# A change to a kernel

A Trainium2 kernel in raw Bass. Each change is traced through the code before it is run; then its result is given, and at the end why.

## The inputs

From the reference program:

~~~python
kernel_name = 'mk_gnn_preln_d4_gnn_r32_5ce2f7'
~~~

The reference program's inputs, by name, type and shape:

~~~text
x: float32 [50000, 256]
src: int32 [50000]
dst: int32 [50000]
edge_attr_2: float32 [50000, 2]
edge_weight: float32 [50000]
L0_gnn_W: float32 [256, 256]
L0_gnn_b: float32 [256]
L0_gnn_mag_w: float32 [1, 256]
L0_gnn_mag_b: float32 [1]
L0_gnn_attn_w: float32 [1, 512]
L1_gnn_w_nbr: float32 [256, 256]
L1_gnn_w_own: float32 [256, 256]
L1_gnn_bias: float32 [256]
L2_gnn_W_s: float32 [256, 256]
L2_gnn_W_t: float32 [256, 256]
L2_gnn_W_attn: float32 [1, 256]
L2_gnn_W_fc: float32 [256, 256]
L2_gnn_b_fc: float32 [256]
L3_gnn_W_forward: float32 [64, 256]
L3_gnn_W_reverse: float32 [64, 256]
L3_gnn_attn_forward: float32 [1, 4, 64]
~~~

## The kernel

This version passes the check below. Parts that the changes do not touch are left out, as marked.

~~~python
from contextlib import ExitStack
import concourse.bass as bass
from concourse import mybir
ALU = mybir.AluOpType
# ... lines 5 to 10 stand in the diff
U = 8
R = 16
BANKS = 8
D = 256
FAR = 1e30
class Phase:
    def __init__(self, nc, name):
        self.nc, self.name, self.sems, self.ctx = nc, name, [], ExitStack()
    def sb(self, name, shape, dt=F32):
        return self.ctx.enter_context(self.nc.sbuf_tensor(f"{self.name}_{name}", shape, dt))
    def ps(self, name, shape, dt=F32):
        return self.ctx.enter_context(self.nc.psum_tensor(f"{self.name}_{name}", shape, dt))
    def sem(self, name):
        self.sems.append(self.nc.alloc_semaphore(f"{self.name}_{name}"))
        return self.sems[-1]
    def sem_per_slot(self, name, n=U):
        return [self.sem(f"{name}{j}") for j in range(n)]
    def close(self):
        self.nc.clear_and_free_semaphores(self.sems)
        self.nc.all_engine_barrier()
        self.ctx.close()
def peeled(engine, count, body):
    body(0, True)
    if count > 1:
        with engine.Fori(1, count) as i:
            body(i, False)
class Chain:
    def __init__(self, engine, sem):
        self.engine, self.sem, self.n = engine, sem, 0
    def __call__(self, instruction):
        self.n += 1
        instruction.then_inc(self.sem, 1)
        self.engine.wait_ge(self.sem, self.n)
def columns(t, c, n=1):
    return t[:, bass.ds(c, n)]
def constants(nc, k):
    ph = Phase(nc, "const")
    ramp_i = ph.sb("ramp_i", [P, k.TC], I32)
    filled, s_done = ph.sem("filled"), ph.sem("done")
    with nc.Block() as block:
        @block.gpsimd
        def _(pool):
            nc.gpsimd.memset(k.ones[:], 1.0).then_inc(filled, 1)
            nc.gpsimd.iota(ramp_i[:], pattern=[[1, k.TC]], base=0, channel_multiplier=0).then_inc(filled, 1)
            pool.wait_ge(filled, 2)
            nc.gpsimd.affine_select(out=k.ident[:], in_=k.ones[:], compare_op=ALU.is_equal, fill=0.0, base=0,
                                    pattern=[[-1, P]], channel_multiplier=1).then_inc(s_done, 1)
            nc.gpsimd.affine_select(out=k.before[:], in_=k.ones[:], compare_op=ALU.is_gt, fill=0.0, base=0,
                                    pattern=[[1, P]], channel_multiplier=-1).then_inc(s_done, 1)
        @block.vector
        def _(dve):
            nc.vector.memset(k.pos_i[:], 0).then_inc(s_done, 1)
            dve.wait_ge(filled, 2)
            nc.vector.tensor_copy(k.ramp[:], ramp_i[:]).then_inc(s_done, 1)
            dve.wait_ge(s_done, 4)
            nc.vector.tensor_copy(k.ident_bf[:], k.ident[:]).then_inc(s_done, 1)
    ph.close()
def load_edges(nc, k, a, rows):
    ph = Phase(nc, "load")
    E, TC, B = k.E, k.TC, k.TC // P
    raw_i = [ph.sb(f"raw_i{n}", [P, B, P], I32) for n in range(2)]
    raw = [ph.sb(f"raw{n}", [P, B, P]) for n in range(3)]
    pair = ph.sb("pair", [P, B, P, 2])
    row_form = ph.sb("row_form", [P, B, P, 5])
    prev_i, prev = ph.sb("prev_i", [P, B], I32), ph.sb("prev", [P, B])
    falls, most = ph.sb("falls", [P, B, P]), ph.sb("most", [P, 1])
    any_fall = ph.sb("any_fall", [1, 1])
    p_falls = ph.ps("p_falls", [P, 512])
    part = [ph.sb(f"part{n}", [P, B, P]) for n in range(2)]
    turned = [ph.ps(f"turned{n}", [P, B * P]) for n in range(5)]
    preset, landed, cast, turn, s_done = (ph.sem(n) for n in ("preset", "landed", "cast", "turn", "done"))
    step, summed, rows_made, rows_put = (ph.sem(n) for n in ("step", "summed", "rows_made", "rows_put"))
    full, rest = E // P, E % P
    def runs():
        for b in range(B):
            n = min(P, full - b * P)
            if n > 0:
                yield slice(0, n), b, slice(0, P), b * P * P, n, P
        if rest:
            yield slice(full % P, full % P + 1), full // P, slice(0, rest), full * P, 1, rest
    def before_runs():
        for b in range(B):
            lo, hi = max(1, b * P), min((b + 1) * P, -(-E // P))
            if hi > lo:
                yield slice(lo - b * P, hi - b * P), b, lo, hi
    n_landed = 64 * len(list(runs())) + 16 * len(list(before_runs()))
    with nc.Block() as block:
        @block.gpsimd
        def _(pool):
            nc.gpsimd.iota(prev_i[:], pattern=[[P * P, B]], base=-1, channel_multiplier=P).then_inc(preset, 1)
            for t in raw_i:
                nc.gpsimd.iota(t[:], pattern=[[P * P, B], [1, P]], base=0, channel_multiplier=P).then_inc(preset, 1)
        @block.sync
        def _(sp):
            sp.wait_ge(preset, 5)
            for at_rows, b, cols, at, n, w in runs():
                for field, t in ((a["src"], raw_i[0]), (a["dst"], raw_i[1]), (a["edge_weight"], raw[2])):
                    sp.dma_start(t[at_rows, b, cols], field[at:at + n * w].rearrange("(n w) -> n w", w=w)).then_inc(landed, 16)
                sp.dma_start(pair[at_rows, b, cols, :].rearrange("n w c -> n (w c)"),
                             a["edge_attr_2"][at:at + n * w, :].rearrange("(n w) c -> n (w c)", w=w)).then_inc(landed, 16)
            for at_rows, b, lo, hi in before_runs():
                sp.dma_start(prev_i[at_rows, b:b + 1],
                             a["dst"][(lo - 1) * P:(hi - 1) * P].rearrange("(n w) -> n w", w=P)[:, P - 1:P],
                             allow_slow_non_contiguous=True).then_inc(landed, 16)
            sp.wait_ge(rows_made, 5)
            for b in range(B):
                n = min(P, k.NT - b * P)
                sp.dma_start(rows[b * P * P:(b * P + n) * P, :].rearrange("(a p) f -> a (p f)", p=P),
                             row_form[0:n, b, :, :].rearrange("a p f -> a (p f)")).then_inc(rows_put, 16)
            sp.wait_ge(rows_put, 16 * B)
        @block.vector
        def _(dve):
            nc.vector.memset(raw[2][:], 0.0).then_inc(preset, 1)
            nc.vector.memset(pair[:], 0.0).then_inc(preset, 1)
            dve.wait_ge(landed, n_landed)
            for n in range(2):
                nc.vector.tensor_copy(raw[n][:], raw_i[n][:]).then_inc(cast, 1)
            for n in range(2):
                nc.vector.tensor_copy(part[n][:], pair[:, :, :, n]).then_inc(cast, 1)
            dve.wait_ge(cast, 4)
            for n, t in enumerate([raw[0], raw[1], raw[2], part[0], part[1]]):
                nc.vector.tensor_copy(row_form[:, :, :, n], t[:]).then_inc(rows_made, 1)
            chain = Chain(dve, step)
            chain(nc.vector.tensor_copy(prev[:], prev_i[:]))
            chain(nc.vector.tensor_tensor(falls[:, :, 0], prev[:], raw[1][:, :, 0], ALU.is_gt))
            chain(nc.vector.tensor_tensor(falls[:, :, 1:P], raw[1][:, :, 0:P - 1], raw[1][:, :, 1:P], ALU.is_gt))
            chain(nc.vector.tensor_reduce(most[:], falls[:].rearrange("p b q -> p (b q)"), AX.X, ALU.max))
            dve.wait_ge(summed, 1)
            chain(nc.vector.tensor_scalar(any_fall[:], p_falls[0:1, 0:1], 0.5, None, ALU.is_gt))
            chain(nc.vector.tensor_copy(k.unsorted[:], any_fall[:]))
            for n in range(5):
                dve.wait_ge(turn, n + 1)
                nc.vector.tensor_copy(k.fields[:, :, n], turned[n][:]).then_inc(s_done, 1)
# ... lines 144 to 154 left out
def rank_phase(nc, k, name, key, payload, width, target, only_if):
    ph = Phase(nc, name)
    NI, NT, NTH = k.NT // U, k.NT, k.NT
    key_i, part_i = ph.sb("key_i", [P, k.TC], I32), ph.sb("part_i", [P, k.TC], I32)
    high, low = ph.sb("high", [P, k.TC]), ph.sb("low", [P, k.TC])
    at_high = [ph.sb(f"at_high{n}", [P, NTH], BF16) for n in range(U)]
    at_low = [ph.sb(f"at_low{n}", [P, P], BF16) for n in range(U)]
# ... lines 162 to 164 left out
    starts = [ph.sb(f"starts{n}", [P, NTH]) for n in range(2)]
    counts, below, upto, zeros = (ph.sb(n, [P, NTH]) for n in ("counts", "below", "upto", "zeros"))
    picked = [ph.sb(f"picked{n}", [P, NTH], BF16) for n in range(2)]
# ... lines 168 to 171 left out
    p_count = p_same[0][:, 0:NTH]
# ... lines 173 to 182 left out
    def hots(i, j, first, which, sem_low, sem_high, mm):
        t = i * U + j
        nc.vector.tensor_scalar(at_low[j][:], k.ramp[:, 0:P], columns(low, t), None, ALU.is_equal).then_inc(sem_low, 1)
        nc.vector.tensor_scalar(at_high[j][:], k.ramp[:, 0:NTH], columns(high, t), None, ALU.is_equal).then_inc(sem_high, 1)
    with nc.Block() as block:
        @block.vector
        def _(dve):
            with engaged(dve):
# ... lines 191 to 194 left out
                chain(nc.vector.tensor_copy(high[:], part_i[:]))
# ... lines 196 to 207 left out
                chain(nc.vector.tensor_copy(below[:], p_rank[0][:, 0:NTH]))
                chain(nc.vector.tensor_tensor_scan(upto[:], p_rank[1][:, 0:NTH], zeros[:], 0.0, ALU.add, ALU.add))
                chain(nc.vector.tensor_tensor(below[:], below[:], upto[:], ALU.add))
                chain(nc.vector.tensor_tensor(starts[0][:], below[:], p_rank[1][:, 0:NTH], ALU.subtract))
                dve.sem_inc(prefix, 1)
                def tiles(i, first):
# ... lines 214 to 220 left out
                    for j in range(U):
# ... lines 222 to 230 left out
                        nc.vector.tensor_tensor(starts[(j + 1) % 2][:], starts[j % 2][:], p_add[j % 2][:, 0:NTH],
# ... lines 232 to 238 left out
                        nc.vector.tensor_tensor_reduce(picked[j % 2][:], at_high[j][:], p_rank[j % 2][:, 0:NTH], 1.0, 0.0,
# ... lines 240 to 246 left out
        def _(pe):
            with engaged(pe):
                def histogram(i, first):
                    for j in range(U):
                        pe.wait_ge(hist_hot, (i * U + j + 1) * 2)
                        nc.tensor.matmul(p_count, at_low[j][:], at_high[j][:], start=first and j == 0, stop=False,
# ... lines 253 to 255 left out
                nc.tensor.matmul(p_rank[0][:, 0:NTH], k.before[:], counts[:], start=True, stop=True)
                nc.tensor.matmul(p_rank[1][:, 0:NTH], k.ones[:], counts[:], start=True, stop=True).then_inc(prefix_mm, 1)
                def tiles(i, first):
                    def head(j):
# ... lines 260 to 263 left out
                        nc.tensor.transpose(p_turn[j % 2][:, 0:P], at_low[j][:], k.ident_bf[:]).then_inc(turned, 1)
                    head(0)
                    for j in range(U):
# ... lines 267 to 279 left out
                        nc.tensor.matmul(p_add[j % 2][:, 0:NTH], at_low[j][:], at_high[j][:], start=True,
# ... lines 281 to 285 left out
                        nc.tensor.matmul(p_rank[j % 2][:, 0:NTH], low_t[j % 2][:], starts[j % 2][:], start=True, stop=False)
                        pe.wait_ge(masked, t + 1)
                        nc.tensor.matmul(p_rank[j % 2][:, 0:NTH], earlier[j % 2][:], at_high[j][:], start=False,
# ... lines 289 to 300 left out
                        nc.scalar.copy(low_tb[j % 2][:], p_turn[j % 2][:, 0:P]).then_inc(copied, 1)
                        nc.scalar.copy(low_t[j % 2][:], p_turn[j % 2][:, 0:P]).then_inc(copied, 1)
                        if not first:
                            act.wait_ge(stored[j], i * 16)
                        nc.scalar.copy(row[:, j, :], payload(t)).then_inc(row_ready, 1)
                peeled(act, NI, tiles)
        @block.gpsimd
        def _(pool):
            with engaged(pool):
                def tiles(i, first):
                    for j in range(U):
                        t = i * U + j
                        pool.wait_ge(index_ready, t + 1)
                        pool.sem_inc(turn_pool, 1)
                        pool.wait_ge(row_ready, t + 1)
                        pool.sem_inc(turn_pool, 1)
                        nc.gpsimd.indirect_dma_start(target, bass.IndirectOffsetOnAxis(rank_i[:, j:j + 1], 0), row[:, j, :],
                                                     None, bounds_check=k.NP - 1, oob_is_err=False).then_inc(stored[j], 16)
                peeled(pool, NI, tiles)
                for j in range(U):
                    pool.wait_ge(stored[j], NI * 16)
    ph.close()
def rank_sources(nc, k, pos_out, ends, score):
    ph = Phase(nc, "rank_src")
    NT, NTH, BLOCKS, FOUR, TWO = k.NT, k.NT, k.NT // U, 4, 2 * U
    key_i, part_i = ph.sb("key_i", [P, k.TC], I32), ph.sb("part_i", [P, k.TC], I32)
    high, low = ph.sb("high", [P, k.TC]), ph.sb("low", [P, k.TC])
    at_low = ph.sb("at_low", [P, NT, P], BF16)
    at_high = [ph.sb(f"at_high{n}", [P, NTH], BF16) for n in range(U)]
    low_t = [ph.sb(f"low_t{n}", [P, P]) for n in range(U)]
    low_tb = [ph.sb(f"low_tb{n}", [P, P], BF16) for n in range(FOUR)]
    earlier = [ph.sb(f"earlier{n}", [P, P], BF16) for n in range(FOUR)]
    starts = [ph.sb(f"starts{n}", [P, NTH]) for n in range(FOUR)]
    counts, below, upto, zeros = (ph.sb(n, [P, NTH]) for n in ("counts", "below", "upto", "zeros"))
    picked = [ph.sb(f"picked{n}", [P, NTH], BF16) for n in range(2)]
    rank_f = ph.sb("rank_f", [P, U])
    take_src, take_dst = ph.sb("take_src", [P, TWO], I32), ph.sb("take_dst", [P, TWO], I32)
    of_src, of_dst = ph.sb("of_src", [P, TWO, 2]), ph.sb("of_dst", [P, TWO, 2])
    p_run = ph.ps("run", [P, 512])
    p_turn = [ph.ps(f"turn{n}", [P, 1024], BF16) for n in range(2)]
    p_same = [ph.ps(f"same{n}", [P, 512]) for n in range(2)]
    p_rank = [ph.ps(f"rank{n}", [P, 512]) for n in range(2)]
    digits, hist_low, hist_high, hist_mm = ph.sem("digits"), ph.sem("hist_low"), ph.sem("hist_high"), ph.sem("hist_mm")
    prefix, prefix_mm, high_hot = ph.sem("prefix"), ph.sem("prefix_mm"), ph.sem("high_hot")
    turned, copied_b, copied, same, masked = (ph.sem(n) for n in ("turned", "copied_b", "copied", "same", "masked"))
    ranked, added, snapped, picked_n, rank_kept = (ph.sem(n) for n in ("ranked", "added", "snapped", "picked_n", "rank_kept"))
    indexed, scored, turn_pool = ph.sem("indexed"), ph.sem("scored"), ph.sem("turn_pool")
    got = ph.sem_per_slot("got", 2)
    def after(engine, sem, count):
        if not isinstance(count, int) or count > 0:
            engine.wait_ge(sem, count)
    def walk(engine, stages):
        deepest = max(lag for lag, _ in stages)
        def tile(i, j):
            for lag, stage in stages:
                t = i * U + j - lag
                if isinstance(t, int) and not 0 <= t < NT:
                    continue
                stage(t, (j - lag) % U)
        for c in range(2 * U):
            tile(c // U, c % U)
        with engine.Fori(2, BLOCKS) as i:
            for j in range(U):
                tile(i, j)
        for j in range(deepest):
            tile(BLOCKS, j)
    with nc.Block() as block:
        @block.vector
        def _(dve):
            chain = Chain(dve, digits)
            chain(nc.vector.memset(zeros[:], 0.0))
            chain(nc.vector.tensor_copy(key_i[:], k.fields[:, :, 0]))
            chain(nc.vector.tensor_scalar(part_i[:], key_i[:], 7, None, ALU.logical_shift_right))
            chain(nc.vector.tensor_copy(high[:], part_i[:]))
# ... lines 375 to 384 stand in the diff
                hot_high(t, j, hist_high)
            walk(dve, [(0, histogram)])
            dve.wait_ge(hist_mm, NT)
            chain(nc.vector.tensor_copy(counts[:], p_run[:, 0:NTH]))
            dve.wait_ge(prefix_mm, 1)
            chain(nc.vector.tensor_copy(below[:], p_rank[0][:, 0:NTH]))
            chain(nc.vector.tensor_tensor_scan(upto[:], p_rank[1][:, 0:NTH], zeros[:], 0.0, ALU.add, ALU.add))
            chain(nc.vector.tensor_tensor(below[:], below[:], upto[:], ALU.add))
            chain(nc.vector.tensor_tensor(p_run[:, 0:NTH], below[:], p_rank[1][:, 0:NTH], ALU.subtract))
            dve.sem_inc(prefix, 1)
            def head(t, j):
                after(dve, ranked, t - U + 1)
                after(dve, added, t - U + 1)
                after(dve, picked_n, t - U + 1)
                hot_high(t, j, high_hot)
            def before_in_tile(t, j):
                dve.wait_ge(same, t + 1)
                after(dve, ranked, t - FOUR + 1)
                nc.vector.tensor_tensor(earlier[j % FOUR][:], p_same[j % 2][:, 0:P], k.before[:],
                                        ALU.mult).then_inc(masked, 1)
            def pick(t, j):
                dve.wait_ge(ranked, t + 1)
                dve.wait_ge(high_hot, t + 1)
                after(dve, picked_n, t - 1)
                if j == 0 and not (isinstance(t, int) and t < U):
                    dve.wait_ge(rank_kept, t // U if isinstance(t, int) else (t >> 3))
                nc.vector.tensor_tensor_reduce(picked[j % 2][:], at_high[j][:], p_rank[j % 2][:, 0:NTH], 1.0, 0.0,
                                               ALU.mult, ALU.add, rank_f[:, j:j + 1]).then_inc(picked_n, 1)
                if j == U - 1:
                    dve.wait_ge(picked_n, t + 1)
                    nc.vector.tensor_copy(columns(pos_out, t - U + 1, U), rank_f[:]).then_inc(rank_kept, 1)
            walk(dve, [(0, head), (2, before_in_tile), (4, pick)])
        @block.tensor
        def _(pe):
            def histogram(t, j):
                pe.wait_ge(hist_low, t + 1)
                pe.wait_ge(hist_high, t + 1)
                nc.tensor.matmul(p_run[:, 0:NTH], at_low[:, bass.ds(t, 1), :].rearrange("p o f -> p (o f)"), at_high[j][:],
                                 start=isinstance(t, int) and t == 0, stop=False, skip_group_check=True).then_inc(hist_mm, 1)
            walk(pe, [(0, histogram)])
            pe.wait_ge(digits, 7)
            nc.tensor.matmul(p_rank[0][:, 0:NTH], k.before[:], counts[:], start=True, stop=True)
            nc.tensor.matmul(p_rank[1][:, 0:NTH], k.ones[:], counts[:], start=True, stop=True).then_inc(prefix_mm, 1)
            pe.wait_ge(prefix, 1)
            def add(t, j):
                pe.wait_ge(high_hot, t + 1)
                pe.wait_ge(snapped, t + 1)
                nc.tensor.matmul(p_run[:, 0:NTH], at_low[:, bass.ds(t, 1), :].rearrange("p o f -> p (o f)"), at_high[j][:],
                                 start=False, stop=False, skip_group_check=True).then_inc(added, 1)
            def turn(t, j):
                after(pe, copied, t - 1)
                nc.tensor.transpose(p_turn[j % 2][:, 0:P],
                                    at_low[:, bass.ds(t, 1), :].rearrange("p o f -> p (o f)"), k.ident_bf[:]).then_inc(turned, 1)
            def match(t, j):
                pe.wait_ge(copied_b, t + 1)
                after(pe, masked, t - 1)
                nc.tensor.matmul(p_same[j % 2][:, 0:P], low_tb[j % FOUR][:], low_tb[j % FOUR][:],
                                 start=True, stop=True, skip_group_check=True).then_inc(same, 1)
            def rank(t, j):
                pe.wait_ge(copied, t + 1)
                pe.wait_ge(snapped, t + 1)
                after(pe, picked_n, t - 1)
                nc.tensor.matmul(p_rank[j % 2][:, 0:NTH], low_t[j][:], starts[j % FOUR][:], start=True, stop=False)
                pe.wait_ge(masked, t + 1)
                pe.wait_ge(high_hot, t + 1)
                nc.tensor.matmul(p_rank[j % 2][:, 0:NTH], earlier[j % FOUR][:], at_high[j][:], start=False,
                                 stop=True).then_inc(ranked, 1)
            walk(pe, [(2, add), (0, turn), (1, match), (3, rank)])
        @block.scalar
        def _(act):
            act.wait_ge(prefix, 1)
            def snap(t, j):
                after(act, added, t)
                after(act, ranked, t - FOUR + 1)
                nc.scalar.copy(starts[j % FOUR][:], p_run[:, 0:NTH]).then_inc(snapped, 1)
# ... lines 460 to 467 left out
        def _(pool):
            def block_of(i, half, uses):
                at = half * U
                nc.gpsimd.tensor_copy(take_src[:, at:at + U], columns(k.src_i, i * U, U)).then_inc(indexed, 1)
                nc.gpsimd.tensor_copy(take_dst[:, at:at + U], columns(k.dst_i, i * U, U)).then_inc(indexed, 1)
                pool.wait_ge(indexed, 2 * (i + 1))
                pool.sem_inc(turn_pool, 1)
                for j in range(at, at + U):
                    nc.gpsimd.indirect_dma_start(of_src[:, j, :], None, ends,
                                                 bass.IndirectOffsetOnAxis(take_src[:, j:j + 1], 0)).then_inc(got[half], 16)
                    nc.gpsimd.indirect_dma_start(of_dst[:, j, :], None, ends,
                                                 bass.IndirectOffsetOnAxis(take_dst[:, j:j + 1], 0)).then_inc(got[half], 16)
            def join(i, half, uses):
                at = half * U
                pool.wait_ge(got[half], 16 * 2 * U * uses)
                nc.gpsimd.tensor_tensor(columns(score, i * U, U), of_src[:, at:at + U, 0], of_dst[:, at:at + U, 1],
# ... lines 484 to 500 left out
def segments(nc, k, name, keys, rows, width, same_prev, same_next, whole, field=0):
# ... lines 502 to 507 left out
    preset, landed, s_done = ph.sem("preset"), ph.sem("landed"), ph.sem("done")
# ... lines 509 to 513 left out
    with nc.Block() as block:
# ... lines 515 to 530 left out
        def _(dve):
# ... lines 532 to 536 left out
            for out, a0, a1 in ((same_prev[:, :, 1:width], key[:, :, 1:width], key[:, :, 0:last]),
# ... lines 538 to 541 left out
                nc.vector.tensor_tensor(out, a0, a1, ALU.is_equal).then_inc(s_done, 1)
# ... lines 543 to 614 left out
def sorted_edges(nc, k, sorted_rows, dst_keys):
    ph = Phase(nc, "sorted")
    B, NT = k.TC // P, k.NT
# ... lines 618 to 620 left out
    preset, landed, split, turn, s_done, kept = (ph.sem(n) for n in ("preset", "landed", "split", "turn", "done", "kept"))
    with nc.Block() as block:
# ... lines 623 to 636 left out
        def _(dve):
# ... lines 638 to 641 left out
            for n in range(5):
                dve.wait_ge(turn, n + 1)
                nc.vector.tensor_copy(k.fields[:, :, n], turned[n][:]).then_inc(s_done, 1)
# ... lines 645 to 652 left out
def edge_columns(nc, k):
    ph = Phase(nc, "columns")
# ... lines 655 to 674 left out
def group_rows(table, base, n=ROWS):
    return table[bass.ds(base, n), :].rearrange("(p g) f -> p g f", g=G)
# ... lines 677 to 710 left out
def tile_rows(table, base, n=G):
    return table[bass.ds(base, n * P), :].rearrange("(g p) f -> p g f", p=P)
def plan(nc, k, dst_row, tables):
    ph = Phase(nc, "plan")
    NT, B, K = k.NT, k.TC // P, k.K
# ... lines 716 to 718 left out
    high_i, high = ph.sb("high_i", [P, B], I32), ph.sb("high", [P, B])
    passed = [ph.sb(f"passed{b}", [P, k.TC]) for b in range(B)]
# ... lines 721 to 734 left out
    with nc.Block() as block:
# ... lines 736 to 749 left out
        def _(dve):
# ... lines 751 to 756 left out
            chain(nc.vector.tensor_copy(high[:], high_i[:]))
            chain(nc.vector.tensor_scalar(last_col[:], tile[:], float(NT), FAR, ALU.is_ge, ALU.mult))
            chain(nc.vector.tensor_tensor(high[:], high[:], last_col[:], ALU.add))
            for b in range(B):
                chain(nc.vector.tensor_scalar(passed[b][:], wide[:, 0:k.TC], high[:, b:b + 1], None, ALU.is_ge))
# ... lines 762 to 776 left out
            for b in range(B):
                chain(nc.vector.tensor_scalar(onehot[b][:], k.edge_tile[:], tile[:, b:b + 1], None, ALU.is_equal))
# ... lines 779 to 824 left out
def by_step(nc, k, name, rows, out):
    ph = Phase(nc, name)
    B, HALF = k.TC // P, (k.K + 1) // 2
# ... lines 828 to 830 left out
    counted, cast, hot, spread_n, s_done = (ph.sem(n) for n in ("counted", "cast", "hot", "spread", "done"))
    with nc.Block() as block:
# ... lines 833 to 836 left out
        def _(dve):
# ... lines 838 to 840 left out
            for b in range(B):
                nc.vector.tensor_scalar(onehot[b][:], k.edge_tile[:], tile[:, b:b + 1], None, ALU.is_equal).then_inc(hot, 1)
            for n in range(2):
                dve.wait_ge(spread_n, n + 1)
                nc.vector.tensor_copy(out[:, n * HALF:(n + 1) * HALF], p_out[n][:, 0:HALF]).then_inc(s_done, 1)
# ... lines 846 to 854 left out
def merge(nc, k, name, base, out, table=None, weight=None, heads=None):
    ph = Phase(nc, name)
    NT, K, NI, LAG = k.NT, k.K, k.NT // U, 4
# ... lines 858 to 872 left out
    def addresses(engine, table, at, n):
        return nc.values_load_multi_w_load_instructions(table[0:1, bass.ds(at, n)], engines=[engine.engine], min_val=0,
                                                        max_val=R * D - D, skip_runtime_bounds_check_because=small)[1]
    def counts(engine, table, at, n):
        values = nc.values_load_multi_w_load_instructions(table[0:1, bass.ds(at, n)], engines=[engine.engine])[1]
# ... lines 878 to 883 left out
    with nc.Block() as block:
# ... lines 885 to 899 left out
        def _(dve):
            def go(i, first, n):
                for j in range(n):
# ... lines 903 to 905 left out
                    if weight is None:
                        ins = nc.vector.tensor_scalar(mask[j][:], k.ramp[:, 0:P], columns(k.dst_at, s), None, ALU.is_equal)
                    else:
                        ins = nc.vector.tensor_scalar(mask[j][:], k.ramp[:, 0:P], columns(k.dst_at, s), columns(weight, s),
                                                      ALU.is_equal, ALU.mult)
# ... lines 911 to 913 left out
        def _(pe):
            for g in range(BANKS):
                nc.tensor.matmul(banks[:, g * 512:g * 512 + D], k.ident[:], k.ramp[:, 0:D], start=True, stop=True
                                 ).then_inc(opened, 1)
            pe.wait_ge(planned, 64)
            def go(i, first, n):
                at = addresses(pe, places, i * (2 * U), 2 * n)
                for j in range(n):
# ... lines 922 to 924 left out
                    nc.tensor.matmul(banks[:, bass.ds(nc.s_assert_within(
                        at[2 * j + 1], 0, (BANKS - 1) * 512, skip_runtime_bounds_check_because=small), D)], mask[j][:], rows[:, bass.ds(at[2 * j], D)],
# ... lines 927 to 980 left out
        def _(pool):
            pool.wait_ge(planned, 64)
            def block(c, i, j, first):
                t = i * R + j
                if table is not None:
                    nc.gpsimd.tensor_copy(take_i[:, j:j + LAG], columns(k.src_i, t, LAG)).then_inc(indexed, 1)
# ... lines 987 to 1000 left out
                for n in range(LAG):
                    nc.gpsimd.indirect_dma_start(rows[:, (j + n) * D:(j + n + 1) * D], None, table,
                                                 bass.IndirectOffsetOnAxis(take_i[:, j + n:j + n + 1], 0)
# ... lines 1004 to 1023 left out
def shares_by_edge(nc, k, shares, out):
    ph = Phase(nc, "share_in")
    NI = k.NT // U
# ... lines 1027 to 1030 left out
    with nc.Block() as block:
        @block.gpsimd
        def _(pool):
            def tiles(i, first):
                for j in range(U):
                    t = i * U + j
                    if j % HALF == 0:
# ... lines 1038 to 1040 left out
                        nc.gpsimd.tensor_copy(take_i[:, j:j + HALF], columns(k.pos_i, t, HALF)).then_inc(indexed, 1)
                        pool.wait_ge(indexed, 2 * i + j // HALF + 1)
                        pool.sem_inc(turn_pool, 1)
                    nc.gpsimd.indirect_dma_start(got[:, j:j + 1], None, shares,
                                                 bass.IndirectOffsetOnAxis(take_i[:, j:j + 1], 0)).then_inc(got_in[j], 16)
            peeled(pool, NI, tiles)
        @block.vector
        def _(dve):
            def tiles(i, first):
                for j in range(U):
                    dve.wait_ge(got_in[j], 16 * (i + 1))
                    if j % HALF == HALF - 1:
                        nc.vector.tensor_copy(columns(out, i * U + j - HALF + 1, HALF), got[:, j - HALF + 1:j + 1]).then_inc(copied, 1)
# ... lines 1054 to 1356 left out
def score_pass(nc, k, name, layer, table_src, table_dst=None, out=None, put=None, messages=None):
    ph = Phase(nc, name)
    NI, LAG = k.NT // U, 4
# ... lines 1360 to 1368 left out
    with nc.Block() as block:
        @block.scalar
        def _(act):
            def index(t, j, late):
# ... lines 1373 to 1376 left out
                nc.scalar.copy(take_a[:, j:j + 1], columns(k.src_i, t)).then_inc(indexed, 1)
                if b is not None:
                    nc.scalar.copy(take_b[:, j:j + 1], columns(k.dst_i, t)).then_inc(indexed, 1)
# ... lines 1380 to 1390 left out
        def _(pool):
            def store(t, j):
                pool.wait_ge(scored, t + 1)
                pool.sem_inc(turn_pool, 1)
                nc.gpsimd.indirect_dma_start(put, bass.IndirectOffsetOnAxis(pos_i[:, j:j + 1], 0), score[:, j, :],
                                             None, bounds_check=k.NP - 1, oob_is_err=False).then_inc(put_s[j], 16)
            def tiles(i, first):
                for j in range(U):
# ... lines 1399 to 1404 left out
                    nc.gpsimd.indirect_dma_start(a[j][:], None, table_src,
                                                 bass.IndirectOffsetOnAxis(take_a[:, j:j + 1], 0)).then_inc(got_a[j], 16)
                    if b is not None:
                        nc.gpsimd.indirect_dma_start(b[j][:], None, table_dst,
                                                     bass.IndirectOffsetOnAxis(take_b[:, j:j + 1], 0)).then_inc(got_b[j], 16)
# ... lines 1410 to 1418 left out
        def _(dve):
            def tiles(i, first):
                for j in range(U):
# ... lines 1422 to 1427 left out
                    if layer == 2:
# ... lines 1429 to 1432 left out
                        nc.vector.tensor_copy(pos_i[:, j:j + 1], columns(k.pos_i, t))
                        nc.vector.tensor_copy(score[:, j, 1:2], k.fields[:, bass.ds(t, 1), 0])
                        nc.vector.tensor_tensor_reduce(z0[:], z1[:], k.attn[:], 1.0, 0.0, ALU.mult, ALU.add,
                                                       score[:, j, 0:1]).then_inc(scored, 1)
                    else:
                        fwd, rev = k.fields[:, bass.ds(t, 1), 3], k.fields[:, bass.ds(t, 1), 4]
                        nc.vector.tensor_scalar(z0[:, 0:64], a[j][:, 64:128], rev, None, ALU.mult)
                        s(nc.vector.tensor_scalar(z0[:, 64:68], a[j][:, 132:136], rev, None, ALU.mult))
                        nc.vector.scalar_tensor_tensor(messages[:, bass.ds(t, 1), 0:64].rearrange("p o f -> p (o f)"),
                                                       a[j][:, 0:64], fwd, z0[:, 0:64], ALU.mult, ALU.add)
                        s(nc.vector.scalar_tensor_tensor(z1[:, 0:4], a[j][:, 128:132], fwd, z0[:, 64:68], ALU.mult, ALU.add))
                        s(nc.vector.scalar_tensor_tensor(out[:, bass.ds(t, 1), :].rearrange("p o f -> p (o f)"),
# ... lines 1445 to 1449 left out
def to_rows(nc, k, name, cols, rows):
    ph = Phase(nc, name)
    p = ph.ps("p", [P, k.TC])
    turned, s_done = ph.sem("turned"), ph.sem("done")
    with nc.Block() as block:
        @block.tensor
        def _(pe):
            for b in range(k.TC // P):
# ... lines 1458 to 1460 left out
        def _(dve):
            dve.wait_ge(turned, 1)
            nc.vector.tensor_copy(rows[:].rearrange("p b q -> p (b q)"), p[:]).then_inc(s_done, 1)
    ph.close()
def powers(nc, k, name, rows, most, power):
    ph = Phase(nc, name)
    less = ph.sb("less", [P, k.TC // P, P])
# ... lines 1468 to 1477 left out
def divide(nc, k, name, power, total, share):
    ph = Phase(nc, name)
    below, inverse = ph.sb("below", [P, k.TC // P, P]), ph.sb("inverse", [P, k.TC // P, P])
# ... lines 1481 to 1537 left out
def head_powers(nc, k, scores):
    ph = Phase(nc, "head_pow")
    NT = k.NT
# ... lines 1541 to 1545 left out
    with nc.Block() as block:
        @block.gpsimd
        def _(pool):
            nc.gpsimd.iota(place_i[:], pattern=[[P, NT]], base=0, channel_multiplier=1).then_inc(counted, 1)
            pool.wait_ge(step, 4)
            nc.gpsimd.partition_all_reduce(all_most[:], most[:], P, bass.bass_isa.ReduceOp.max).then_inc(reduced, 1)
# ... lines 1552 to 1568 left out
def head_shares(nc, k, powers):
    hold = Phase(nc, "heads")
    B, NT = k.TC // P, k.NT
# ... lines 1572 to 1574 left out
    cols = [ph.sb(f"cols{n}", [P, k.TC]) for n in range(4)]
    p = [ph.ps(f"p{n}", [P, k.TC]) for n in range(4)]
    cleared, split, turned, s_done = (ph.sem(n) for n in ("cleared", "split", "turned", "done"))
    with nc.Block() as block:
        @block.vector
        def _(dve):
            for n in range(4):
                nc.vector.memset(cols[n][:, NT:k.TC], 0.0).then_inc(cleared, 1)
                nc.vector.tensor_copy(cols[n][:, 0:NT], powers[:, :, n]).then_inc(split, 1)
            for n in range(4):
                dve.wait_ge(turned, n + 1)
                nc.vector.tensor_copy(rows[n][:].rearrange("p b q -> p (b q)"), p[n][:]).then_inc(s_done, 1)
# ... lines 1587 to 1599 left out
    p = [ph.ps(f"p{n}", [P, k.TC]) for n in range(4)]
    step, shared, turned, s_done = (ph.sem(n) for n in ("step", "shared", "turned", "done"))
    with nc.Block() as block:
        @block.vector
        def _(dve):
# ... lines 1605 to 1609 left out
            for n in range(4):
                dve.wait_ge(turned, n + 1)
                nc.vector.tensor_copy(powers[:, :, n], p[n][:, 0:NT]).then_inc(s_done, 1)
# ... lines 1613 to 1621 left out
def weights(nc, k, a):
# ... lines 1623 to 1631 left out
    p_flat = ph.ps("p_flat", [P, 512])
    p_attn = ph.ps("p_attn", [P, 512])
    landed, turned, s_done = ph.sem("landed"), ph.sem("turned"), ph.sem("done")
    loads = [(square[n][:], a[name].rearrange("(d p) i -> p d i", p=P)) for n, name in enumerate(names)]
    loads += [(flat[0][:], a["L3_gnn_W_forward"]), (flat[1][:], a["L3_gnn_W_reverse"])]
    loads += [(k.w1[:, :, 0:D], a["L1_gnn_w_nbr"].rearrange("(c p) o -> p c o", p=P)),
              (k.w1[:, :, D:2 * D], a["L1_gnn_w_own"].rearrange("(c p) o -> p c o", p=P)),
              (k.own_bias[:], a["L1_gnn_bias"].rearrange("(o f) -> o f", o=1).to_broadcast([P, D])),
              (k.bias0[:, 0:D], a["L0_gnn_b"].rearrange("(o f) -> o f", o=1).to_broadcast([P, D])),
              (k.bias0[:, D:D + 1], a["L0_gnn_mag_b"].rearrange("(o f) -> o f", o=1).to_broadcast([P, 1])),
              (k.attn[:], a["L2_gnn_W_attn"].to_broadcast([P, D])),
              (k.fc_bias[:], a["L2_gnn_b_fc"].rearrange("(o f) -> o f", o=1).to_broadcast([P, D]))]
    thin = [(k.w0[:, c, D:D + 1], a["L0_gnn_mag_w"][:, c * P:(c + 1) * P].rearrange("o p -> p o")) for c in range(2)]
    thin += [(attn0[:, d, s:s + 1], a["L0_gnn_attn_w"][:, s * D + d * P:s * D + (d + 1) * P].rearrange("o p -> p o"))
             for d in range(2) for s in range(2)]
    thin += [(bias0[:, d:d + 1], a["L0_gnn_b"][d * P:(d + 1) * P].rearrange("(p o) -> p o", o=1)) for d in range(2)]
    thin += [(attn3[:, n:n + 1], a["L3_gnn_attn_forward"][0, n:n + 1, :].rearrange("o p -> p o")) for n in range(4)]
    with nc.Block() as block:
        @block.sync
        def _(sp):
            for to, frm in loads + thin:
                sp.dma_start(to, frm, allow_slow_non_contiguous=True).then_inc(landed, 16)
        @block.tensor
        def _(pe):
            pe.wait_ge(landed, 16 * len(loads + thin))
            for n in range(4):
                for c in range(2):
                    for d in range(2):
                        nc.tensor.transpose(p_turn[n][:, c * D + d * P:c * D + (d + 1) * P],
                                            square[n][:, d, c * P:(c + 1) * P], k.ident[:])
            for n in range(2):
                for c in range(2):
                    nc.tensor.transpose(p_flat[:, (c * 2 + n) * 64:(c * 2 + n) * 64 + 64], flat[n][:, c * P:(c + 1) * P],
                                        k.ident[0:64, 0:64])
            for c in range(2):
                for d in range(2):
                    nc.tensor.matmul(p_attn[:, 2 * c:2 * c + 2], square[0][:, d, c * P:(c + 1) * P], attn0[:, d, :],
                                     start=d == 0, stop=d == 1)
                for n in range(2):
                    nc.tensor.matmul(p_attn[:, 8 + (c * 2 + n) * 4:12 + (c * 2 + n) * 4], flat[n][:, c * P:(c + 1) * P],
                                     attn3[:], start=True, stop=True)
            pe.wait_ge(spread_out, 2)
            for d in range(2):
                ins = nc.tensor.matmul(p_attn[:, 4:6], bias_rows[:, d, :], attn0[:, d, :], start=d == 0, stop=d == 1)
            ins.then_inc(turned, 1)
        @block.vector
        def _(dve):
            dve.wait_ge(landed, 16 * len(loads + thin))
            nc.vector.tensor_tensor(k.both_bias[:], k.own_bias[:], k.fc_bias[:], ALU.add).then_inc(s_done, 1)
            for d in range(2):
                nc.vector.tensor_scalar(bias_rows[:, d, :], k.ones[:], bias0[:, d:d + 1], None, ALU.mult).then_inc(spread_out, 1)
            dve.wait_ge(turned, 1)
            to = [k.w0[:, :, 0:D], k.w2[:, :, 0:D], k.w2[:, :, D:2 * D], k.w2[:, :, 2 * D:3 * D]]
            for n in range(4):
                nc.vector.tensor_copy(to[n], p_turn[n][:].rearrange("p (c o) -> p c o", c=2)).then_inc(s_done, 1)
            nc.vector.tensor_copy(k.w3[:, :, 0:P], p_flat[:, 0:2 * P].rearrange("p (c o) -> p c o", c=2)).then_inc(s_done, 1)
            nc.vector.tensor_copy(k.w0[:, :, D + 1:D + 3], p_attn[:, 0:4].rearrange("p (c o) -> p c o", c=2)).then_inc(s_done, 1)
            nc.vector.tensor_copy(k.w3[:, :, P:P + 8], p_attn[:, 8:24].rearrange("p (c o) -> p c o", c=2)).then_inc(s_done, 1)
            nc.vector.tensor_copy(k.bias0[:, D + 1:D + 3], p_attn[:, 4:6]).then_inc(s_done, 1)
    ph.close()
class Kept:
    pass
def gnn_kernel(nc, a, out, check=None):
    k = Kept()
    k.N, k.E = a["x"].shape[0], a["src"].shape[0]
    k.NT = -(-max(k.N, k.E) // (P * U)) * U
    k.NP = k.NT * P
    k.TC = -(-(k.NT + U) // P) * P
    B = k.TC // P
    assert k.N == k.E and k.N % G == 0
    def dram(name, shape):
        return nc.dram_tensor(name, shape, F32).ap()
    with ExitStack() as ctx:
        def sb(name, shape, dt=F32):
            return ctx.enter_context(nc.sbuf_tensor(name, shape, dt))
# ... lines 1707 to 1713 stand in the diff
        k.dst_row, k.weight_row = sb("dst_row", [P, B, P]), sb("weight_row", [P, B, P])
        k.edge_tile, k.dst_at = sb("edge_tile", [P, k.K + 1]), sb("dst_at", [P, k.K + 1])
        k.d_prev, k.d_next, k.d_whole = sb("d_prev", [P, B, P]), sb("d_next", [P, B, P]), sb("d_whole", [P, B])
        until_heads = ctx.enter_context(ExitStack())
        def early(name, shape, dt=F32):
            return until_heads.enter_context(nc.sbuf_tensor(name, shape, dt))
        k.w0, k.w1 = early("w0", [P, 2, D + 3]), early("w1", [P, 2, 2 * D])
        k.w2, k.w3 = early("w2", [P, 2, 3 * D]), early("w3", [P, 2, P + 8])
        k.bias0, k.own_bias = early("bias0", [P, D + 3]), early("own_bias", [P, D])
        k.attn, k.fc_bias, k.both_bias = early("attn", [P, D]), early("fc_bias", [P, D]), early("both_bias", [P, D])
        k.products = {0: [(D + 3, k.w0)], 1: [(2 * D, k.w1)],
                      2: [(2 * D, k.w2[:, :, 0:2 * D]), (D, k.w2[:, :, 2 * D:3 * D])], 3: [(P + 8, k.w3)], 4: []}
        sorted_rows, k.dst_keys = dram("sorted_rows", (k.NP, 5)), dram("dst_keys", (k.NP,))
        scores, shares = dram("scores", (k.NP, 2)), dram("shares", (k.NP, 1))
        k.plan = [nc.dram_tensor(n, (1, w), I32).ap() for n, w in
                  (("places", 2 * k.K + 2), ("needs", (k.K + 1) // 2), ("flush_at", k.NT), ("free_at", k.NT))]
        h0, ends0 = dram("h0", (k.NP, D)), dram("ends0", (k.NP, 2))
        h1, from_src, to_dst, h2, h3 = (dram(n, (k.NP, w)) for n, w in
                                        (("h1", D), ("from_src", D), ("to_dst", D), ("h2", D), ("h3", P + 8)))
        mix0, own1, x2, own2, x3 = (dram(n, (k.NP, D)) for n in ("mix0", "own1", "x2", "own2", "x3"))
        constants(nc, k)
        weights(nc, k, a)
        load_edges(nc, k, a, sorted_rows)
        rank_phase(nc, k, "by_dst", k.fields[:, :, 1],
                   lambda t: k.fields[:, bass.ds(t, 1), :].rearrange("p o f -> p (o f)"), 5, sorted_rows,
                   only_if=k.unsorted)
        sorted_edges(nc, k, sorted_rows, k.dst_keys)
        segments(nc, k, "dst_seg", k.dst_keys.rearrange("(r c) -> r c", c=1), k.NT, P, k.d_prev, k.d_next, k.d_whole)
        edge_columns(nc, k)
        plan(nc, k, k.dst_row, k.plan)
        node_pass(nc, k, 0, a["x"], tables=(h0, ends0))
        hold = Phase(nc, "soft0")
        score = hold.sb("score", [P, k.TC])
        rows, most, power, total = (hold.sb(n, [P, B, P]) for n in ("rows", "most", "power", "total"))
        at_step = hold.sb("at_step", [P, k.K + 1])
        zero = hold.sem("zero")
        with nc.Block() as block:
            @block.vector
            def _(dve):
                nc.vector.memset(score[:], 0.0).then_inc(zero, 1)
        rank_sources(nc, k, k.pos_i, ends0, score)
        to_rows(nc, k, "rows0", score, rows)
        segment_reduce(nc, k, "max0", rows, k.d_prev, k.d_next, k.d_whole, "max", most)
        powers(nc, k, "pow0", rows, most, power)
        segment_reduce(nc, k, "sum0", power, k.d_prev, k.d_next, k.d_whole, "sum", total)
        divide(nc, k, "share0", power, total, rows)
        by_step(nc, k, "steps0", rows, at_step)
        merge(nc, k, "merge0", h0, mix0, table=h0, weight=at_step)
        hold.close()
        node_pass(nc, k, 1, a["x"], mixed_in=mix0, tables=(h1, own1))
        hold = Phase(nc, "soft1")
        at_step = hold.sb("at_step", [P, k.K + 1])
        by_step(nc, k, "steps1", k.weight_row, at_step)
        merge(nc, k, "merge1", own1, x2, table=h1, weight=at_step)
        hold.close()
        node_pass(nc, k, 2, x2, tables=(from_src, to_dst, h2, own2))
        score_pass(nc, k, "score2", 2, from_src, to_dst, put=scores)
        shares_by_source(nc, k, scores, shares)
        hold = Phase(nc, "soft2")
        share, rows = hold.sb("share", [P, k.TC]), hold.sb("rows", [P, B, P])
        at_step = hold.sb("at_step", [P, k.K + 1])
        zero = hold.sem("zero")
        with nc.Block() as block:
            @block.vector
            def _(dve):
                nc.vector.memset(share[:], 0.0).then_inc(zero, 1)
        shares_by_edge(nc, k, shares, share)
        to_rows(nc, k, "rows2", share, rows)
        by_step(nc, k, "steps2", rows, at_step)
        merge(nc, k, "merge2", own2, x3, table=h2, weight=at_step)
        hold.close()
        node_pass(nc, k, 3, x3, tables=(h3,))
        until_heads.close()
        hold = Phase(nc, "soft3")
# ... lines 1788 to 1791 left out
        merge(nc, k, "merge3", x3, out, heads=(
            lambda t: messages[:, bass.ds(t, 1), :].rearrange("p o f -> p (o f)"),
            lambda t: head_scores[:, bass.ds(t, 1), :].rearrange("p o f -> p (o f)")))
# ... lines 1795 to 1812 left out
~~~

## The check

Each version is built for the chip and then run in the instruction-level simulator with its race detector on. The run must end, and the outputs must be finite and agree with the reference within bounds. A version can fail by a data race, a semaphore race, a deadlock, NaN or inf, wrong values, a read of memory that it has not written, or a refusal by the build. The simulator fills memory that was never written with NaN and refuses most reads of bytes that still belong to an earlier tile.

## Change 1, to the kernel above

~~~diff
--- before.py
+++ after.py
@@ -5,6 +5,7 @@
 ACT = mybir.ActivationFunctionType
 AX = mybir.AxisListType
 F32 = mybir.dt.float32
+F16 = mybir.dt.float16
 BF16 = mybir.dt.bfloat16
 I32 = mybir.dt.int32
 P = 128
@@ -375,10 +376,10 @@
             chain(nc.vector.tensor_scalar(part_i[:], key_i[:], P - 1, None, ALU.bitwise_and))
             chain(nc.vector.tensor_copy(low[:], part_i[:]))
             def hot_low(t, j):
-                nc.vector.tensor_scalar(at_low[:, bass.ds(t, 1), :].rearrange("p o f -> p (o f)"), k.ramp[:, 0:P],
+                nc.vector.tensor_scalar(at_low[:, bass.ds(t, 1), :].rearrange("p o f -> p (o f)"), k.ramp_h[:, 0:P],
                                         columns(low, t), None, ALU.is_equal).then_inc(hist_low, 1)
             def hot_high(t, j, done):
-                nc.vector.tensor_scalar(at_high[j][:], k.ramp[:, 0:NTH], columns(high, t), None, ALU.is_equal).then_inc(done, 1)
+                nc.vector.tensor_scalar(at_high[j][:], k.ramp_h[:, 0:NTH], columns(high, t), None, ALU.is_equal).then_inc(done, 1)
             def histogram(t, j):
                 hot_low(t, j)
                 after(dve, hist_mm, t - U + 1)
@@ -1707,7 +1708,7 @@
         k.ones, k.ident, k.before = sb("ones", [P, P]), sb("ident", [P, P]), sb("before", [P, P])
         k.unsorted = sb("unsorted", [1, 1], I32)
         k.ident_bf = sb("ident_bf", [P, P], BF16)
-        k.ramp = sb("ramp", [P, k.TC])
+        k.ramp, k.ramp_h = sb("ramp", [P, k.TC]), sb("ramp_h", [P, k.TC], F16)
         k.fields = sb("fields", [P, k.TC, 5])
         k.src_i, k.dst_i, k.pos_i = (sb(n, [P, k.TC], I32) for n in ("src_i", "dst_i", "pos_i"))
         k.K = 2 * k.NT - 1
~~~

### Trace

1. The hunks, in order.
- Header: adds the name `F16 = mybir.dt.float16`. No buffer is touched.
- `rank_sources`, `hot_low`: the streamed input changes from `k.ramp[:, 0:P]` to `k.ramp_h[:, 0:P]`. The output stays `at_low[:, t, :]` (BF16), the scalar stays `columns(low, t)` (F32), and the increment on `hist_low` stays.
- `rank_sources`, `hot_high`: the input changes from `k.ramp[:, 0:NTH]` to `k.ramp_h[:, 0:NTH]`. The increment on `done` (`hist_high` or `high_hot`) stays.
- `gnn_kernel`: allocates `k.ramp_h = sb("ramp_h", [P, k.TC], F16)` beside `k.ramp`. This adds TC × 2 bytes per partition for the whole kernel.

2. Legality of the new operand. `tensor_scalar` on VectorE would read an fp16 SBUF stream, compare it with an fp32 `[P, 1]` scalar and write bf16. The Trainium skill's VectorE page says the engine computes in fp32 internally and converts stream elements on load, and that a scalar operand is read at its own dtype. Mixed dtypes are therefore legal. fp16 holds integers exactly up to 2048; the columns read are 0..127 for `hot_low` and 0..NT-1 for `hot_high`, which NT tiles of this size would have to exceed 2048 to break. Precision raises no fault on these lines.

3. Space. The growth is 2·TC bytes per partition, where TC is a multiple of 128: 256 bytes for TC = 128, 512 for TC = 256. The total cannot be formed from the printed parts, and the growth is small. No refusal is shown here.

4. Who writes `k.ramp_h` before its first read? The allocation only reserves bytes; `sb` is `nc.sbuf_tensor(name, shape, dt)`, with no initial value. The natural producer is `constants`, printed in full. Its GpSimd block writes `k.ones`, `ramp_i`, `k.ident` and `k.before`. Its vector block is:
- `nc.vector.memset(k.pos_i[:], 0)`
- `nc.vector.tensor_copy(k.ramp[:], ramp_i[:])`
- `nc.vector.tensor_copy(k.ident_bf[:], k.ident[:])`

None names `ramp_h`, and the diff adds no line there. The name is new with this diff, so no line of the earlier version, printed or left out, can refer to it: a reference to `k.ramp_h` on the `Kept` object would have raised an attribute error in the passing version. The diff's only uses are the allocation and the two reads. There is thus no writer under that name.

5. Could the bytes be written under another name? `k.ramp_h` is allocated in the outer `ExitStack` of `gnn_kernel`, alongside the other kept tensors, and lives until that context ends. Phases allocate later and free their own tensors; none overlaps a live tensor. No earlier tensor in that stack is printed as freed before it. An overrun of a neighbour such as `k.ramp` would be the only route: `tensor_copy(k.ramp[:], ramp_i[:])` covers exactly `[P, TC]` fp32, matching its own shape. The bytes stay unwritten.

6. First read, by hand. In `rank_sources` the vector block runs the digit chain and then `walk(dve, [(0, histogram)])`. At c = 0, `tile(0, 0)` calls `histogram(0, 0)`, which runs `hot_low(0, 0)`: `tensor_scalar(at_low[:, 0, :], k.ramp_h[:, 0:128], low[:, 0], is_equal)`. All 128 partitions × 256 bytes are unwritten and hold the simulator's NaN fill. `hot_high(0, 0, hist_high)` follows with `ramp_h[:, 0:NTH]`. Middle trips, in `Fori(2, BLOCKS)`, and the last, t = NT-1, read the same columns.

7. How does it show first? One question is whether NaN reaches an output. `is_equal` of NaN with a digit gives 0, so every one-hot would be finite zero; counts would be 0, ranks 0, and `pos_out` 0. Unchecked, that would surface later as wrong positions in `k.pos_i`. The read itself comes before any of that, on the first `tensor_scalar` of the histogram, and the check lists a read of memory not written as a failure in its own right. So the read is met ahead of both wrong values and NaN propagation.

8. Remaining places. The waits and increments (`hist_low`, `hist_high`, `high_hot`, `hist_mm`, `digits` at 7) are unchanged, so no semaphore count moves. `rank_phase`'s `hots` still reads `k.ramp`, which `constants` writes. fp16 and bf16 might let the instruction run in a faster VectorE mode, which changes timing only; both ends remain guarded by the same semaphores.

9. Weighing. One fault is certain on every schedule: `k.ramp_h` is allocated and read but written by nothing, first met in `hot_low(0, 0)`. Wrong ranks would be the consequence if the read were let through. The forecast is a failure by a read of never-written memory.

Verdict before the run: it reads memory that it has not written, or goes out of bounds (chance of passing: 2 in 100).

### Result

The version read memory that it had not written, or went out of bounds.

~~~text
RuntimeError: Attempt to read data for sbuf tensor ramp_h (id: 12) accessed memory that's uninitialized
~~~

## Trying a fix

Steps 4 and 6 found this fault: the message's sbuf tensor `ramp_h` is `k.ramp_h`, read first in `hot_low(0, 0)` with no writer. A repair must fill all TC columns; `constants` holds the source `ramp_i` and already waits for it, so the copy belongs there.

~~~diff
--- before.py
+++ after.py
@@ -66,4 +66,5 @@
             dve.wait_ge(s_done, 4)
             nc.vector.tensor_copy(k.ident_bf[:], k.ident[:]).then_inc(s_done, 1)
+            nc.vector.tensor_copy(k.ramp_h[:], ramp_i[:]).then_inc(s_done, 1)
     ph.close()
 def load_edges(nc, k, a, rows):
~~~

The copy writes the whole of `k.ramp_h` after `dve.wait_ge(filled, 2)`, and the phase's closing barrier precedes every reader. Its increment of `s_done` follows `dve.wait_ge(s_done, 4)` on the same engine, so that count stays true. Integers this small are exact in fp16. The remaining risk is a second fault hidden behind the read, such as a race in the histogram; the unchanged waits make it unlikely. Chance of passing: 94 in 100.

The patched version passed the check.

The run confirms that the added copy supplies the data and that the count of 4 before it still holds; the patched version was not run on a chip. The patch cures the fault and gives up nothing of the change. The try's "must fill all TC columns" is too strong: the reads take only `k.ramp_h[:, 0:P]` and `k.ramp_h[:, 0:NTH]`, and `NTH` is `k.NT`, less than `k.TC`. No printed line shows another place to mend.

## Why change 1 failed

The deciding rule comes from the check: a VectorE read of SBUF that was never written is refused. Before the change both reads took `k.ramp`, which `constants` fills from `ramp_i` before `ph.close()` and its barrier. A chip would be harmed too: the code compares digits with whatever bytes lie in that allocation, so the one-hots would be arbitrary (not run).

The trace in hindsight. Step 4 decided it: it listed the writes in `constants` and found none to the new name. Step 6 placed the first read in `hot_low`, which the message does not contradict. Step 2's finding that an fp16 operand beside an fp32 scalar is legal, and the space question of step 3, are settled for the build and the simulator by the patched version, which passed with the same tensor and reads. Step 8's claim that the unchanged waits still count right holds for the failing version and for the patched one: the added increment of `s_done` comes after `dve.wait_ge(s_done, 4)`. Step 5 leaned partly on allocations in left-out lines, and the message agrees with it.

To carry over. When a change points reads at a newly allocated constant, find the instruction that fills the bytes read, and see that it is ordered before the first read. If one is added beside others that share a semaphore, see whether its increment is ordered after each wait on that semaphore, or after the increments that the wait counts; recount any wait for which it is neither.
